# A change to a kernel

A Trainium2 kernel in raw Bass. Each change is traced through the code before it is run; then its result is given, and at the end why.

## The inputs

The reference program's inputs, by name, type and shape:

~~~text
x: float32 [32, 112, 320]
ctx_2048: float32 [32, 375, 512]
fside_S_0: float32 [112]
L0_xattn_Wq: float32 [320, 320]
L0_xattn_Wk: float32 [320, 512]
L0_xattn_Wv: float32 [320, 512]
L0_xattn_Wk_ip: float32 [320, 512]
L0_xattn_Wv_ip: float32 [320, 512]
L0_xattn_Wo: float32 [320, 320]
L0_xattn_bo: float32 [320]
L1_xattn_W_q: float32 [320, 320]
L1_xattn_W_k: float32 [512, 320]
L1_xattn_W_v: float32 [512, 320]
L1_xattn_W_k_ip: float32 [512, 320]
L1_xattn_W_v_ip: float32 [512, 320]
L1_xattn_W_out: float32 [320, 320]
L1_xattn_b_out: float32 [320]
~~~

## The kernel

This version passes the check below. Parts that the changes do not touch are left out, as marked.

~~~python
from contextlib import ExitStack
import concourse.bass as bass
from concourse import mybir
from concourse.alu_op_type import AluOpType as ALU
B, S, C, T, E = 32, 112, 320, 375, 512
H, D = 20, 16
TEXT0, TEXT1, NIP = 77, 371, 4
KW = 384
GH, NG = 4, 5
QW = GH * S
FV0, FV1 = D + 1, D + 1 + NIP
ROWS = [128, 128, 115]
PV_PARTS = [((0, 1), (2,), (3, 4)), ((0, 1, 2, 3), (4,))]
PV_SETS = ((0, 1, 2), (3, 4))
SETS_FROM = 2
EPS2 = 1e-24
QROWS = [(0, 3), (3 * D, 2), (5 * D, 1)]
KPART = [0, 0, 0, 1, 1, 2]
HALVES = [(0, 12), (12, 20)]
MT = [(0, 0), (128, 0), (192, 64)]
NI = B * NIP
GO = [0, T - NIP, T - NIP + 243]
TEXT_TILE = 3
QUAD = 4
KST_FIRST = [2, 0, 3, 1, 4, 5, 0, 1]
NT, NIT = QUAD * TEXT0, T - TEXT0
class Order:
    def __init__(self):
        self.stages, self.nth, self.many = [], {}, {}
        self.ring, self.slot, self.freed = {}, {}, {}
    def add(self, kind, *key):
        self.many[kind] = self.many.get(kind, 0) + 1
        self.nth[kind, key] = self.many[kind]
        self.stages.append((kind, key))
    def at(self, kind, *key):
        return self.nth[kind, key]
    def share(self, buffer, slots, what, signal, value):
        ends = self.ring.setdefault(buffer, [])
        self.slot[buffer, what] = len(ends) % slots
        self.freed[buffer, what] = ends[len(ends) - slots] if len(ends) >= slots else None
        ends.append((signal, value))
    def borrow(self, buffer, slots, what):
        ends = self.ring.get(buffer, [])
        self.slot[buffer, what] = len(ends) % slots
        self.freed[buffer, what] = ends[len(ends) - slots] if len(ends) >= slots else None
def stage_order():
# ... lines 47 to 49 left out
    def in_bank(what, signal, value):
        o.share("R", 3, what, signal, value)
    def flush():
        now = later[:]
        later.clear()
        for stage in now:
            o.add(*stage)
    def warm(bank, n):
        key = (o.many.get("warm", 0), bank, n)
        o.add("warm", *key)
        if bank == "R":
            o.borrow("R", 3, ("warm",) + key)
    def keys(b, l, m):
        o.add("k", b, l, m)
        in_bank(("k", b, l, m), "k_rem", o.at("k", b, l, m))
        o.share("rem", 2, ("k", b, l, m), "k_low", o.at("k", b, l, m))
    def text_keys(n):
        first = n // QUAD * QUAD + QUAD
        if n % QUAD and first < B:
            keys(first, "t", n % QUAD - 1)
            if n % QUAD == 3 and first + QUAD < B:
                o.add("text_ctx", first + QUAD)
    def queries(b, l):
        o.add("q", b, l)
        in_bank(("q", b, l), "q_rem", o.at("q", b, l))
    def text_values(b):
        o.add("v_mm", b, 0, TEXT_TILE)
        in_bank(("v", b, 0, TEXT_TILE), "v_copied", o.at("v_mm", b, 0, TEXT_TILE))
        flush()
        o.add("v", b, 0, TEXT_TILE)
# ... lines 80 to 122 left out
    def maxima(b, l, between):
        for h in range(0, H, 5):
            for h0, wide in ((h, True), (h + 3, False)):
                o.add("s_max", b, l, h0, wide)
                if wide:
                    o.share("ST", 1, ("s_max", b, l, h0), "s_max_read", o.at("s_max", b, l, h0, wide))
                else:
                    for part in ("PV", "NS"):
                        o.share(part, 1, ("s_max", b, l, h0), "s_max_read", o.at("s_max", b, l, h0, wide))
                between()
        return m_rows(b, l)
    def m_rows(b, l):
        yield
        o.add("m_T", b, l)
        in_bank(("m_T", b, l), "m_hi", o.at("m_T", b, l))
        yield
        o.add("m_split", b, l)
    def scores(b, l, g):
        n = uses[0]
        uses[0] += 1
        o.add("scores", b, l, g, n)
        if l == 0:
            o.share("ST", 1, ("scores", n), "p_whole", n + 1)
        return n
# ... lines 147 to 160 left out
    def groups0(b, between):
        prev = None
        for g in range(NG + 1):
            n = scores(b, 0, g) if g < NG else None
            between(g)
            if g in (3, 5):
                turn(b, 0, g // 2 - 1)
            if g:
                o.add("pv0", b, g - 1, prev)
                o.share("PV", 1, ("pv", prev), "pv_read", prev + 1)
            prev = n
    def turn(b, l, part):
        o.add("pvT", b, l, part)
        in_bank(("pvT", b, l, part), "pvT_read", o.at("pvT", b, l, part))
# ... lines 175 to 210 left out
        yield
        o.add("x1_T", b)
        in_bank(("x1_T", b), "x1_T_copied", o.at("x1_T", b))
        yield
        queries(b, 1)
    def finish1(b):
        o.add("v_ip", b)
        o.add("ns_copy", b)
        yield
        o.add("ns_T", b)
        in_bank(("ns_T", b), "d_bound", b + 1)
        yield
        o.add("fuse", b)
        yield
        o.add("ip_softmax", b)
        yield
        o.add("ip_T", b)
        in_bank(("ip_T", b), "ip_T_copied", o.at("ip_T", b))
        yield
        o.add("ip_mm", b)
        in_bank(("ip_mm", b), "ip_added", o.at("ip_mm", b))
        yield
        o.add("o_T", b, 1)
        in_bank(("o_T", b, 1), "o_T_copied", o.at("o_T", b, 1))
        yield
        o.add("o_mm", b, 1)
        in_bank(("o_mm", b, 1), "x_added", o.at("o_mm", b, 1))
        o.add("out", b)
    def take(pieces, n):
        for _ in range(n):
            next(pieces, None)
# ... lines 242 to 291 left out
    def among():
        n = next(gaps)
        if n:
            warm("R", n)
# ... lines 296 to 302 left out
    for b in range(B + 1):
# ... lines 304 to 306 left out
        first, last = iter(()), iter(())
        def among0(g):
            take(rows1, 1)
            if not b and g == 2:
                o.add("k_stack", 1, 0, 0)
            if not b and g == 3:
                o.add("ctx", 2)
            take(pieces, 1 if b + 1 < B and (b or g < 4) else 0)
            if g < 2:
                flush()
        def among1(g, end):
            if g or not end:
                take(first, 1)
            if b + 1 == B and g == 0 and not end:
                warm("NS", 9)
            if g == 0 and b + 1 < B:
                take(pieces, 1)
            if end and g == 2 and b < B:
                o.add("k_stack", b, 1, 0)
# ... lines 326 to 359 left out
        if b + 1 < B:
            o.add("xn", b + 1)
        if b and b + 2 < B:
            o.add("ctx", b + 2)
        if not b:
            o.add("text_rest", 1)
        count = [0]
        rows0 = iter(())
        def between():
            count[0] += 1
            if count[0] > 9:
                take(rows0, 1)
            if count[0] in (1, 2, 3, 5, 7, 9, 10):
                take(last, 1)
            if count[0] in (2, 4, 6, 8, 11, 12, 14, 16):
                take(pieces, 1)
            if not b and count[0] > 9:
                warm("R", (4, 0, 2, 3, 2, 3, 3)[count[0] - 10])
            if b + 1 == B:
                warm("R", 2)
        if b + 1 < B:
            rows0 = maxima(b + 1, 0, between)
            take(rows0, 1)
        if b + 1 == B:
            take(pieces, 4)
        if b < B:
            rows1 = maxima(b, 1, between)
            take(rows1, 1)
        if b + 1 == B:
            take(rows1, 9)
        take(rows0, 9)
        for n in (17, 0, 0, 2, 5, 3, 0):
            take(last, 1)
            if n and b == B:
                warm("R", n)
        take(pieces, 99)
    return o
class Waiter:
    def __init__(self, engine):
        self.engine, self.passed = engine, {}
    def wait_ge(self, sem, value):
        if self.passed.get(sem.name, 0) < value:
            self.passed[sem.name] = value
            self.engine.wait_ge(sem, value)
class Steps:
    def __init__(self):
        self.n = 0
    def one(self):
        self.n += 1
        return 1
def xattn_two_layers(nc, a, out):
    fp32, f32r, bf16 = mybir.dt.float32, mybir.dt.float32r, mybir.dt.bfloat16
    ACT, X = mybir.ActivationFunctionType, mybir.AxisListType.X
    ctx = ExitStack()
    with ctx:
        def sb(name, shape, dt=fp32):
            return ctx.enter_context(nc.sbuf_tensor(name, shape, dt))
        def pb(name, shape, dt=fp32):
            return ctx.enter_context(nc.psum_tensor(name, shape, dt))
        def sem(name):
            return ctx.enter_context(nc.semaphore(name))
        kd = [nc.dram_tensor(f"k_split{l}", [B, 3, C, T], bf16, kind="Internal").ap() for l in range(2)]
        qd = [nc.dram_tensor(f"q_split{l}", [B, 3, C, S], bf16, kind="Internal").ap() for l in range(2)]
        vipd = nc.dram_tensor("v_ip", [B * NIP, C], fp32, kind="Internal").ap()
# ... lines 424 to 434 left out
        Qs = [sb(f"Qs{i}", [102, H, S], bf16) for i in range(2)]
# ... lines 436 to 466 left out
        m1 = sb("m1", [S, H])
        mrem = sb("mrem", [2 * H, S])
        ms = sb("ms", [2 * H, 3, S], bf16)
        sip = [sb(f"sip{i}", [S, H, NIP]) for i in range(2)]
        num = sb("num", [S, H, NIP])
        zs = sb("zs", [S, H])
        zq = sb("zq", [S, H])
        d2 = sb("d2", [S, H])
        fus = [sb(f"fus{i}", [S, H, NIP]) for i in range(2)]
        sm = [sb(f"sm{i}", [S, H]) for i in range(3)]
# ... lines 477 to 495 left out
        vipf = pvt_all[:, 0:C]
        ST = pb("ST", [128, 3, 512])
        PN = pb("PN", [128, 2, 512])
        PV, NS = PN[:, 0, :], PN[:, 1, :]
        R = [pb(f"R{i}", [128, 512]) for i in range(3)]
        k_mm, k_hi, k_rem, k_mid, k_mid_act, k_low, k_ready = (
            sem(n) for n in ("k_mm", "k_hi", "k_rem", "k_mid", "k_mid_act", "k_low", "k_ready"))
        q_mm, q_hi, q_rem, q_mid, q_low = (sem(n) for n in ("q_mm", "q_hi", "q_rem", "q_mid", "q_low"))
        v_mm, v_copied = (sem(n) for n in ("v_mm", "v_copied"))
        c_hi, c_low, c_image, wk_hi, wk_low, c_pads = (
            sem(n) for n in ("c_hi", "c_low", "c_image", "wk_hi", "wk_low", "c_pads"))
        g_mm, g_hi, g_lo, g4_scaled, w4_copied = (sem(n) for n in ("g_mm", "g_hi", "g_lo", "g4_scaled", "w4_copied"))
        s_max_mm, s_max_read, m_T, m_hi, m_low = (
            sem(n) for n in ("s_max_mm", "s_max_read", "m_T", "m_hi", "m_low"))
        s_mm, p_whole, p_round, w_made = (sem(n) for n in ("s_mm", "p_whole", "p_round", "w_made"))
        pv_mm, pv_read, pvT, pvT_read, o_added = (sem(n) for n in ("pv_mm", "pv_read", "pvT", "pvT_read", "o_added"))
        y_mm, w_times_y, ns_added, ns_mm, ns_read, ns_T = (
            sem(n) for n in ("y_mm", "w_times_y", "ns_added", "ns_mm", "ns_read", "ns_T"))
        d_bound, d_root, fused, fus_less, ip_exp, ip_weights, ip_T, ip_T_copied, ip_mm, ip_added, num_read = (
            sem(n) for n in ("d_bound", "d_root", "fused", "fus_less", "ip_exp", "ip_weights", "ip_T", "ip_T_copied",
                             "ip_mm", "ip_added", "num_read"))
        o_T, o_T_copied, o_mm, x_added, x1_T, x1_T_copied = (
            sem(n) for n in ("o_T", "o_T_copied", "o_mm", "x_added", "x1_T", "x1_T_copied"))
        kip_mm, kip_hi, kip_rem, kip_mid, kip_low = (sem(n) for n in ("kip_mm", "kip_hi", "kip_rem", "kip_mid", "kip_low"))
        vip_mm, vip_copied, nip_mm, nip_max, nip_root, csq_made, ones_set, vbd_made = (
            sem(n) for n in ("vip_mm", "vip_copied", "nip_mm", "nip_max", "nip_root", "csq_made", "ones_set", "vbd_made"))
        pads_set, pool_set, oT_ones, v_mask, wv_hi, wv_low = (
            sem(n) for n in ("pads_set", "pool_set", "oT_ones", "v_mask", "wv_hi", "wv_low"))
        act_step, dve_step, pool_step = (sem(n) for n in ("act_step", "dve_step", "pool_step"))
        freed_by = {"k_rem": k_rem, "k_low": k_low, "q_rem": q_rem, "v_copied": v_copied, "g_lo": g_lo,
                    "m_hi": m_hi, "w_times_y": w_times_y, "o_T_copied": o_T_copied, "x_added": x_added,
                    "x1_T_copied": x1_T_copied, "d_bound": d_bound, "ip_T_copied": ip_T_copied, "ip_added": ip_added,
                    "kip_rem": kip_rem, "vip_copied": vip_copied, "nip_max": nip_max, "s_max_read": s_max_read,
                    "p_whole": p_whole, "p_round": p_round, "pv_read": pv_read, "pvT_read": pvT_read, "ns_read": ns_read}
# ... lines 530 to 535 left out
        d_m = [sem(f"d_m{i}") for i in range(2)]
# ... lines 537 to 541 left out
        at, slot = o.at, o.slot
        def k_width(key):
            return {"t": NT, 1: TEXT1}.get(key[1], NIT)
        def k_rows(key):
            b, l, m = key
            return ((0, 0, 64), (1, 64, 128)) if l is None or (l, m) == ("t", 2) else ((0 if l == "t" else l, 0, 128),)
        nk = {key: n - 1 for (kind, key), n in o.nth.items() if kind == "k"}
        def staged(j):
            return KST_FIRST[j] if j < len(KST_FIRST) else j % 2
        kw_count, kw_after, kws_of = {}, {}, {}
        for key, j in nk.items():
            parts = [range(key[0], key[0] + 1)]
            if key[1] == "t":
                parts = [range(1), range(1, 2), range(2, QUAD)] if j < len(KST_FIRST) else [range(key[0], key[0] + QUAD)]
            for l_, _, _ in k_rows(key):
                i = staged(j)
                for part in parts:
                    kw_count[l_, i] = kw_count.get((l_, i), 0) + 16 * len(part)
                    for b in part:
                        kws_of.setdefault((b, l_), {})[i] = kw_count[l_, i]
                kw_after.setdefault(j, []).append((d_kw[l_][i], kw_count[l_, i]))
        kst_before, last_in = {}, {}
        for j in range(len(nk)):
            kst_before[j], last_in[staged(j)] = last_in.get(staged(j)), j
        def free(w, buffer, what):
            if o.freed[buffer, what]:
                signal, value = o.freed[buffer, what]
                w.wait_ge(freed_by[signal], value)
        def context(b):
            return ctx_raw if b else ctx_raw0
        def rows(name):
            return a[name].rearrange("(k e) c -> e k c", e=128)
        def p0_place(g):
            return (p32[0][:], p32[1][:], w2[0], w2[1], p32[0][:])[g]
        def pv0_place(g):
            return ((PV, 0), (PV, 2 * S), (NS, 0), (PV, 0), (PV, 2 * S))[g]
        def v_place(l, t):
            if t == TEXT_TILE:
                return V0t, TEXT0
            n = (119 if l == 0 else 115) if t == 2 else 128
            return (V0 if l == 0 else V1)[0:n, t], n
        k_odd = {}
        for key, j in nk.items():
            k_odd[key] = sum(1 for i in nk.values() if i <= j and i % 2 == j % 2)
        def tensor(e):
            w = Waiter(e)
            for kind, key in o.stages:
# ... lines 589 to 718 left out
                elif kind == "s_max":
                    b, l, h0, wide = key
                    n, to = (3, ST) if wide else (2, PN)
                    w.wait_ge(d_kr[l][0 if h0 + n <= HALVES[0][1] else 1], 96 * (b + 1))
                    w.wait_ge(d_qr[l], 48 * (b + 1))
                    if wide:
# ... lines 725 to 730 left out
                    h = h0 + n - 1
                    e.matmul(to[0:S, n - 1, 0:T], Qs[l][0:96, h, :], Ks[l][0:96, h, 0:T], start=True,
                             stop=True).then_inc(s_max_mm, 1)
                elif kind == "m_T":
                    b, l = key
                    n = 2 * H if l == 0 else H
                    free(w, "R", ("m_T", b, l))
                    w.wait_ge(s_max_read, 8 * at("m_T", b, l))
                    e.transpose(R[slot["R", ("m_T", b, l)]][0:n, 0:S], (m0, m1)[l][:], ident[0:S, 0:S]).then_inc(m_T, 1)
                elif kind == "scores":
                    b, l, g, n = key
                    m = 102 if l == 0 else 100
                    w.wait_ge(d_m[l], (96, 48)[l] * (b + 1))
                    free(w, "ST", ("scores", n))
                    for u in range(3):
                        for h in range(GH):
                            if u < 2 or h < GH - 1:
                                e.matmul(ST[:, u, S * h:S * h + S], Ks[l][0:m, GH * g + h, 128 * u:128 * u + 128],
                                         Qs[l][0:m, GH * g + h, :], start=True, stop=True)
                    h = GH * g + GH - 1
                    e.matmul(ST[:, 2, S * GH - S:S * GH], Ks[l][0:m, h, 256:384], Qs[l][0:m, h, :], start=True,
                             stop=True).then_inc(s_mm, 1)
                elif kind == "pv0":
                    b, g, n = key
                    p = p32[n % 2]
# ... lines 756 to 899 left out
        def vector(e):
            w, own = Waiter(e), Steps()
            def tt(to, x, y, op):
                return e.tensor_tensor(to, x, y, op)
            def stt(to, x, s, y, op0, op1):
                return e.scalar_tensor_tensor(out=to, in0=x, scalar=s, in1=y, op0=op0, op1=op1)
            for kind, key in o.stages:
# ... lines 907 to 952 left out
                elif kind == "key_weights":
                    i, = key
                    for k in range(4):
                        w.wait_ge(wk_hi, 4 * i + k + 1)
                        tt(wkl[i][:, k, :], wkraw[i][:, k, :], wkh[i][:, k, :].bitcast(fp32), ALU.subtract).then_inc(wk_low, 1)
                elif kind == "weights":
                    l, = key
                    raw = (wkip, wvip, wv0raw)[l]
                    w.wait_ge(wv_hi, at("weights", l))
                    tt(wvl[l][:], raw, wvh[l][:].bitcast(fp32), ALU.subtract).then_inc(wv_low, 1)
                elif kind == "weights_done":
                    w.wait_ge(d_vw, 16)
                elif kind == "g":
# ... lines 966 to 970 left out
                    if t == 2:
                        lo.then_inc(dve_step, own.one())
                        r, made = R[slot["R", ("g", b, t)]], own.n
                        tt(g4[0:n, 2, :], r[0:n, T + 1:T + 1 + NIP], g4[0:n, 2, :], ALU.add).then_inc(dve_step, own.one())
                        w.wait_ge(dve_step, made)
                        lo_ = Gl[0:n, q:q + n]
                        tt(lo_, r[0:n, 0:n], lo_.bitcast(fp32), ALU.add)
                        w.wait_ge(dve_step, own.n)
                        tt(g4[0:n, 2, :], r[0:n, n:n + NIP], g4[0:n, 2, :], ALU.add).then_inc(g_lo, 1)
                        continue
                    if gw > n:
                        lo = tt(Gl[0:n, q + n:q + gw], ps[:, n:gw], Gh[0:n, q + n:q + gw].bitcast(fp32), ALU.subtract)
                    lo.then_inc(g_lo, 1)
                elif kind == "q":
# ... lines 985 to 988 left out
                    if i > 1:
                        w.wait_ge(q_low, i - 1)
                    stt(qrem[:], ps, 0.25, qst[:, :, 0, :], ALU.mult, ALU.subtract).then_inc(q_rem, 1)
                    w.wait_ge(q_rem, i)
                    e.tensor_copy(qst[:, :, 1, :], qrem[:]).then_inc(q_mid, 1)
                elif kind == "s_max":
                    b, l, h0, wide = key
                    n, to = (3, ST) if wide else (2, PN)
                    w.wait_ge(s_max_mm, at("s_max", *key))
                    if h0 == 0 and ("m_T", (b - 1, l)) in o.nth:
                        w.wait_ge(m_T, at("m_T", b - 1, l))
                    if l == 0:
                        e.reduce_max(m0[:, h0:h0 + n], to[0:S, 0:n, 0:TEXT0], X)
                        e.reduce_max(m0[:, H + h0:H + h0 + n], to[0:S, 0:n, TEXT0:T], X).then_inc(s_max_read, 1)
                    else:
                        if b >= 2:
                            w.wait_ge(fused, b - 1)
                        e.reduce_max(m1[:, h0:h0 + n], to[0:S, 0:n, 0:TEXT1], X)
                        e.tensor_copy(sip[b % 2][:, h0:h0 + n, :], to[0:S, 0:n, TEXT1:T]).then_inc(s_max_read, 1)
                elif kind == "p_round":
                    n, = key
                    k = at("p_round", n)
                    w.wait_ge(p_round, k)
                    w.wait_ge(c_low, 4 * min(B, (k - 1) // NG + 3))
                    for m in range(2):
                        for signal, value in kw_after[nk[0, "t", m]]:
                            w.wait_ge(signal, value)
                    if k > 2:
                        w.wait_ge(ns_mm, k - 2)
                    stt(w2[n % 2], p32[n % 2][:], 2.0, pr[n % 2][:].bitcast(fp32), ALU.mult, ALU.subtract).then_inc(w_made, 1)
                elif kind == "y":
                    b, g, n = key
                    k = at("p_round", n)
                    for j in range(3):
# ... lines 1023 to 1025 left out
                        wj = w2[n % 2][0:nj, QW * j:QW * j + QW]
                        tt(wj, R[slot["R", ("y", n, j)]][0:nj, 0:QW], wj, ALU.mult).then_inc(w_times_y, 1)
                elif kind == "pvT":
                    b, l, part = key
# ... lines 1030 to 1035 left out
                    if l == 0:
# ... lines 1037 to 1041 left out
                        if b >= 2:
                            w.wait_ge(o_T, at("o_T", b - 2, 1))
                        e.reciprocal(z, ps[:, :, D:D + 1]).then_inc(dve_step, own.one())
                        w.wait_ge(dve_step, own.n)
                        tt(acc[:, 0:nb, :], ps[:, :, 0:D], z.to_broadcast([S, nb, D]), ALU.mult).then_inc(pvT_read, 1)
                        w.wait_ge(pvT_read, i)
                        halves = acc[:, 0:nb, :].rearrange("p (g c h) d -> p g c (h d)", c=2, h=GH)
                        tt(o_sum[:, c0:c0 + D * nb // 2].rearrange("p (g f) -> p g f", f=GH * D), halves[:, :, 0, :],
                           halves[:, :, 1, :], ALU.add).then_inc(o_added, 1)
                    else:
                        h0 = 4 * GH * part
                        if b:
                            w.wait_ge(num_read, b)
                            w.wait_ge(o_T, at("o_T", b - 1, 1))
                        w.wait_ge(o_T, at("o_T", min(b + 1, B - 1), 0))
                        e.reciprocal(z, ps[:, :, D:D + 1]).then_inc(dve_step, own.one())
                        e.tensor_copy(zs[:, h0:h0 + nb].unsqueeze(2), ps[:, :, D:D + 1])
                        e.tensor_copy(num[:, h0:h0 + nb, :], ps[:, :, D + 1:FV1])
                        w.wait_ge(dve_step, own.n)
                        tt(o_sum[:, D * h0:D * h0 + D * nb].rearrange("p (h d) -> p h d", d=D), ps[:, :, 0:D],
                           z.to_broadcast([S, nb, D]), ALU.mult).then_inc(pvT_read, 1)
                elif kind == "o_mm":
                    b, l = key
                    r, x_ = R[slot["R", ("o_mm", b, l)]], x1[b % 2]
                    w.wait_ge(o_mm, at("o_mm", b, l))
                    if l == 0:
                        w.wait_ge(d_xn, 16 * (b + 1))
                        if b >= 2:
                            w.wait_ge(d_out[b % 2], 16 * (b // 2))
                        tt(x_[:], r[0:S, 0:C], xn[:], ALU.add).then_inc(x_added, 1)
                    else:
                        w.wait_ge(x1_T, b + 1)
                        tt(x_[:], r[0:S, 0:C], x_[:], ALU.add).then_inc(x_added, 1)
                elif kind == "ns_T":
                    b, = key
                    w.wait_ge(pvT_read, at("pvT", b, 1, 1))
                    tt(zq[:], zs[:], zs[:], ALU.mult).then_inc(dve_step, own.one())
                    w.wait_ge(ns_T, b + 1)
                    w.wait_ge(dve_step, own.n)
                    stt(d2[:].rearrange("p (g h) -> p g h", h=GH), zq[:].rearrange("p (g h) -> p g h", h=GH), EPS2 / 2,
                        R[slot["R", ("ns_T", b)]][0:S, 0:128].rearrange("p (h g) -> p g h", g=32)[:, 0:NG], ALU.mult,
                        ALU.max).then_inc(d_bound, 1)
                elif kind == "fuse":
                    b, = key
                    f0, f1 = fus
                    w.wait_ge(d_root, b + 1)
                    e.reciprocal(sm[0][:], d2[:]).then_inc(dve_step, own.one())
                    w.wait_ge(dve_step, own.n)
                    tt(f1[:], num[:], sm[0][:].unsqueeze(2).to_broadcast([S, H, NIP]), ALU.mult).then_inc(num_read, 1)
                    w.wait_ge(num_read, b + 1)
                    tt(f0[:], f1[:], sip[b % 2][:], ALU.add).then_inc(fused, 1)
                    w.wait_ge(fused, b + 1)
                    e.reduce_max(sm[1][:], f0[:], X).then_inc(dve_step, own.one())
                    w.wait_ge(dve_step, own.n)
                    tt(f1[:], f0[:], sm[1][:].unsqueeze(2).to_broadcast([S, H, NIP]), ALU.subtract).then_inc(fus_less, 1)
                elif kind == "ip_softmax":
                    b, = key
                    f0, f1 = fus
                    w.wait_ge(ip_exp, b + 1)
                    e.reduce_sum(sm[1][:], f0[:], X).then_inc(dve_step, own.one())
                    w.wait_ge(dve_step, own.n)
                    e.reciprocal(sm[2][:], sm[1][:]).then_inc(dve_step, own.one())
                    w.wait_ge(dve_step, own.n)
                    if b:
                        w.wait_ge(ip_T, b)
                    w.wait_ge(d_load["small"], 48)
                    stt(f1[:], f0[:], side[:, 0:1], sm[2][:].unsqueeze(2).to_broadcast([S, H, NIP]), ALU.mult,
                        ALU.mult).then_inc(ip_weights, 1)
                elif kind == "ip_mm":
                    b, = key
                    w.wait_ge(ip_mm, b + 1)
                    tt(o_sum[:], R[slot["R", ("ip_mm", b)]][0:S, 0:C], o_sum[:], ALU.add).then_inc(ip_added, 1)
        def scalar(e):
            w = Waiter(e)
            def copy(to, x, scale=1.0):
                return e.activation(to, x, ACT.Copy, scale=scale)
            for kind, key in o.stages:
                if kind == "start":
                    w.wait_ge(pool_set, 1)
                elif kind == "split":
# ... lines 1122 to 1126 left out
                    for k in range(4):
                        copy(ch[b % 2][:, k, 0:T], context(b)[:, k, :]).then_inc(c_hi, 1)
                elif kind == "key_weights":
                    i, = key
                    w.wait_ge(d_load[("wkip0", "wk1")[i]], 16)
                    for k in range(4):
                        copy(wkh[i][:, k, :], wkraw[i][:, k, :]).then_inc(wk_hi, 1)
                elif kind == "k":
                    b, l, m = key
# ... lines 1136 to 1138 left out
                    if kst_before[j] is not None:
                        for signal, value in kw_after[kst_before[j]]:
                            w.wait_ge(signal, value)
                    if key == (0, "t", 2):
                        w.wait_ge(c_low, 4)
                    copy(s[:, 0, 0:n], r[:, 0:n]).then_inc(k_hi, 1)
                    if j % 2 == 0:
                        w.wait_ge(k_rem, j + 1)
                        copy(s[:, 1, 0:n], rem[slot["rem", ("k",) + key]][:, 0:n]).then_inc(k_mid_act, 1)
                elif kind == "image_keys":
                    for m in range(3):
                        w.wait_ge(kip_mm, m + 1)
                        copy(kip[:, m, 0, :], R[slot["R", ("image_keys", m)]][:, 0:NI]).then_inc(kip_hi, 1)
                elif kind == "image_values":
                    nv = ninv[:].rearrange("p b n -> p (b n)")
# ... lines 1154 to 1158 left out
                elif kind == "v_mask":
                    w.wait_ge(d_load["mip"], 16)
                    for signal, value in kw_after[5]:
                        w.wait_ge(signal, value)
                elif kind == "weights":
                    l, = key
                    w.wait_ge(d_load[("wvip0", "wv1", "wv0")[l]], 16)
                    copy(wvh[l][:], (wkip, wvip, wv0raw)[l]).then_inc(wv_hi, 1)
                elif kind == "weights_done":
                    w.wait_ge(wv_low, 3)
                    w.wait_ge(d_vw, 16)
                elif kind == "v":
# ... lines 1171 to 1175 left out
                    if b:
                        w.wait_ge(pv_mm, pv_nth["pv1" if l else "pv0", b - 1])
                    copy(to[:, :, 0:D], ps, scale).then_inc(v_copied, 1)
                elif kind == "g":
                    b, t = key
# ... lines 1181 to 1187 left out
                    if gw > n:
                        copy(Gh[0:n, q + n:q + gw], ps[:, n:gw])
                    copy(g4[0:n, t, :], ps[:, gw:gw + NIP]).then_inc(g_hi, 1)
                elif kind == "w4":
                    b, = key
                    w.wait_ge(g4_scaled, b + 1)
                    if b:
                        w.wait_ge(pv_mm, pv_nth["pv1", b - 1])
                    copy(V1[:, :, :, D + 1:FV1], g4[:].unsqueeze(2).to_broadcast([128, 3, H, NIP])).then_inc(w4_copied, 1)
                elif kind == "q":
                    b, l = key
                    ps = R[slot["R", ("q",) + key]][:, 0:384].rearrange("p (m q) -> p m q", m=3)[:, :, 0:S]
                    i = at("q", b, l)
                    w.wait_ge(q_mm, i)
                    if i > 1:
                        w.wait_ge(d_qw[q_before[key][1]], 48 * (q_before[key][0] + 1))
                    copy(qst[:, :, 0, :], ps, 0.25).then_inc(q_hi, 1)
                elif kind == "m_T":
                    b, l = key
                    n, i = 2 * H if l == 0 else H, at("m_T", b, l)
                    r = R[slot["R", ("m_T", b, l)]]
                    w.wait_ge(m_T, i)
                    if i > 1:
                        w.wait_ge(d_m[m_before[key][1]], (96, 48)[m_before[key][1]] * (m_before[key][0] + 1))
                    copy(mrem[0:n, :], r[0:n, 0:S], -1.0)
                    copy(ms[0:n, 0, :], r[0:n, 0:S], -1.0).then_inc(m_hi, 1)
                elif kind == "scores":
                    b, l, g, n = key
                    st = ST[:, :, 0:QW]
                    to = p32[n % 2][:]
                    w.wait_ge(s_mm, n + 1)
                    if l == 0 and b < SETS_FROM:
                        if n >= 2:
                            w.wait_ge(pv_mm, n - 1)
                    elif l == 0:
                        to = p0_place(g)
# ... lines 1224 to 1228 left out
                    else:
                        w.wait_ge(pv_mm, n - min(g, 1))
                        if g > 1:
                            w.wait_ge(w_made, NG * b + g - 1)
                    e.activation(to.rearrange("p (u q) -> p u q", u=3), st, ACT.Exp).then_inc(p_whole, 1)
                elif kind == "pv0_set":
                    b, which, first = key
# ... lines 1236 to 1239 left out
                    if which == 0:
                        w.wait_ge(pvT, at("pvT", b - 1, 0, 1))
                        w.wait_ge(pv_mm, first + 3)
                        copy(pvt[0][:, 2, :], NS[:, 0:2 * S]).then_inc(pv_read, 1)
                elif kind in ("pv0", "pv1"):
                    b, g, n = key
# ... lines 1246 to 1250 left out
                    elif l:
                        for signal, value in kw_after[nk[0, "t", 2]]:
                            w.wait_ge(signal, value)
                    copy(pvt[l][:, g, :], PV[:, 0:(2 - l) * S]).then_inc(pv_read, 1)
                elif kind == "p_round":
                    n, = key
                    k = at("p_round", n)
                    if k > 2:
                        w.wait_ge(y_mm, 3 * (k - 2))
                        w.wait_ge(w_made, k - 2)
                    e.activation(pr[n % 2][:].rearrange("p (u q) -> p u q", u=3), ST[:, :, 0:QW], ACT.Exp).then_inc(p_round, 1)
                elif kind == "o_T":
                    b, l = key
# ... lines 1264 to 1272 left out
                    copy(oT[:, 0:2, :], r[:, 0:2 * S].rearrange("p (k q) -> p k q", k=2))
                    copy(oT[0:64, 2, :], r[0:64, 2 * S:3 * S]).then_inc(o_T_copied, 1)
                elif kind == "x1_T":
                    b, = key
# ... lines 1277 to 1279 left out
                    copy(x1T[:, 0:2, 0:S], r[:, 0:2 * S].rearrange("p (k q) -> p k q", k=2))
                    copy(x1T[0:64, 2, 0:S], r[0:64, 2 * S:3 * S]).then_inc(x1_T_copied, 1)
                elif kind == "ns_copy":
                    b, = key
                    w.wait_ge(ns_mm, NG * (b + 1))
                    if b:
                        w.wait_ge(ns_T, b)
                    copy(nss[:], NS[:, 0:S]).then_inc(ns_read, 1)
                    e.preload_act_table(ACT.Sqrt)
                elif kind == "ns_T":
                    b, = key
                    w.wait_ge(d_bound, b + 1)
                    e.activation(d2[:], d2[:], ACT.Sqrt, scale=2.0).then_inc(d_root, 1)
                    e.preload_act_table(ACT.Exp)
                elif kind == "fuse":
                    b, = key
                    w.wait_ge(fus_less, b + 1)
                    e.activation(fus[0][:], fus[1][:], ACT.Exp).then_inc(ip_exp, 1)
                elif kind == "ip_T":
                    b, = key
                    w.wait_ge(ip_T, b + 1)
                    if b:
                        w.wait_ge(ip_mm, b)
                    copy(prT[:], R[slot["R", ("ip_T", b)]][0:H * NIP, 0:S]).then_inc(ip_T_copied, 1)
        def gpsimd(e):
            w, own = Waiter(e), Steps()
            def less(to, x, y):
                return e.tensor_tensor(to, x, y, ALU.subtract)
            for kind, key in o.stages:
                if kind == "w4":
# ... lines 1310 to 1312 left out
                    e.tensor_tensor(g4[:], g4[:], ninv[:, b, :].unsqueeze(1).to_broadcast([128, 3, NIP]),
                                    ALU.mult).then_inc(g4_scaled, 1)
                elif kind == "start":
                    for i in range(2):
# ... lines 1317 to 1329 left out
                elif kind == "k":
# ... lines 1331 to 1338 left out
                    if key in ready_nth:
# ... lines 1340 to 1342 left out
                        w.wait_ge(kip_low, 3)
                        e.tensor_copy(s[r0:128, :, n:n + NIP], kip[r0:128, mk, :, NIP * b:NIP * b + NIP]).then_inc(k_ready, 1)
                        w.wait_ge(k_ready, ready_nth[key])
                elif kind == "split":
# ... lines 1347 to 1379 left out
        def sync(e):
            w = Waiter(e)
            def load(name):
                simple = {"wk0": (wkt[:], rows("wk0")), "wkip0": (wkraw[0], rows("wkip0")), "cip": (cip, rows("cip")),
                          "wkip1": (wkip, rows("wkip1")), "wq0": (wq[0][:], rows("wq0")), "mip": (mip[:], a["mip"]),
                          "ident": (ident[:], a["ident"]), "wvip1": (wvip, rows("wvip1")), "wk1": (wkraw[1], rows("wk1")),
                          "wv0": (wv0raw, rows("wv0")), "wvip0": (wkip, rows("wvip0")), "wo0": (wo[0][:], rows("wo0")),
                          "wq1": (wq[1][:], rows("wq1")), "wo1": (wo[1][:], rows("wo1")), "wv1": (wvip, rows("wv1"))}
                e.dma_start(*simple[name]).then_inc(d_load[name], 16)
            for kind, key in o.stages:
# ... lines 1390 to 1449 left out
                elif kind == "k":
# ... lines 1451 to 1456 left out
                    for l_, r0, r1 in k_rows(key):
                        if l == "t":
                            for i in range(1 if j < len(KST_FIRST) else QUAD):
                                e.dma_start(kd[l_][b + i][:, c0:c0 + r1 - r0, 0:TEXT0].rearrange("a r t -> r a t"),
                                            kst[staged(j)][r0:r1, :, TEXT0 * i:TEXT0 * i + TEXT0]).then_inc(
                                                d_kw[l_][staged(j)], 16)
                        else:
                            t0 = 0 if l == 1 else TEXT0
                            e.dma_start(kd[l_][b][:, c0:c0 + r1 - r0, t0:T].rearrange("a r t -> r a t"),
                                        kst[staged(j)][r0:r1, :, 0:T - t0]).then_inc(d_kw[l_][staged(j)], 16)
                elif kind == "text_rest":
                    for m in range(3):
                        j = nk[0, "t", m]
                        for l, r0, r1 in k_rows((0, "t", m)):
                            for i in (range(1, 2), range(2, QUAD))[key[0]]:
                                e.dma_start(kd[l][i][:, 128 * m:128 * m + r1 - r0, 0:TEXT0].rearrange("a r t -> r a t"),
                                            kst[staged(j)][r0:r1, :, TEXT0 * i:TEXT0 * i + TEXT0]).then_inc(
                                                d_kw[l][staged(j)], 16)
                elif kind == "k_stack":
                    b, l, part = key
                    h0, h1 = HALVES[part]
                    for i, value in kws_of[b, l].items():
                        w.wait_ge(d_kw[l][i], value)
                    if b:
                        w.wait_ge(s_mm, s_nth[b - 1, l, 2 if part == 0 else 4])
                    for g in range(6):
                        e.dma_start(Ks[l][D * g:D * g + D, h0:h1, 0:T],
                                    kd[l][b, KPART[g], D * h0:D * h1, :].rearrange("(h d) t -> d h t", d=D)).then_inc(
                                        d_kr[l][part], 16)
                elif kind == "q":
                    b, l = key
                    w.wait_ge(q_low, at("q", b, l))
                    for m, (c0, r0) in enumerate(MT):
                        e.dma_start(qd[l][b][:, c0 + r0:c0 + 128, :].rearrange("a r q -> r a q"),
                                    qst[r0:128, m, :, :]).then_inc(d_qw[l], 16)
                elif kind == "q_stack":
                    b, l = key
                    w.wait_ge(d_qw[l], 48 * (b + 1))
                    if b:
                        w.wait_ge(s_mm, s_nth[b - 1, l, 4])
                    for r0, parts in QROWS:
                        e.dma_start(Qs[l][r0:r0 + D * parts, :, :],
                                    qd[l][b, 0:parts].rearrange("a (d h) q -> (a d) h q", d=D)).then_inc(d_qr[l], 16)
                elif kind == "m_split":
                    b, l = key
                    w.wait_ge(m_low, at("m_split", b, l))
                    if b:
                        w.wait_ge(s_mm, s_nth[b - 1, l, 4])
                    for c in range(2 if l == 0 else 1):
                        for u in range(3):
                            r0 = 96 + 3 * c + u
                            e.dma_start(Qs[l][r0:r0 + 1, :, :], ms[H * c:H * c + H, u, :]).then_inc(d_m[l], 16)
                elif kind == "v_ip":
                    b, = key
                    w.wait_ge(d_vw, 16)
                    if b:
                        w.wait_ge(ip_mm, b)
                    e.dma_start(vbd[:], vipd[NIP * b:NIP * b + NIP, :].rearrange("(a n) c -> a n c", a=1).to_broadcast(
                        [H, NIP, C])).then_inc(d_v, 16)
                elif kind == "out":
                    b, = key
                    w.wait_ge(x_added, at("o_mm", b, 1))
                    e.dma_start(out[b], x1[b % 2][:]).then_inc(d_out[b % 2], 16)
            w.wait_ge(d_out[0], 16 * (B // 2))
            w.wait_ge(d_out[1], 16 * (B // 2))
        pv_nth, s_nth, ready_nth, q_before, m_before = {}, {}, {}, {}, {}
        q_last, m_last = None, None
        for kind, key in o.stages:
# ... lines 1525 to 1542 left out
def kernel(**inputs):
# ... lines 1544 to 1550 left out
    wk1 = g["L1_xattn_W_k"]
    def padded(w, *below):
        o = np.zeros((384, C), np.float32)
        o[0:C] = w
        for r in below:
            o[C] = r
        return o
    def by_dimension(w):
        return w.reshape(C, H, D).transpose(0, 2, 1).reshape(C, C)
    xT = np.zeros((384, B * S + 16), np.float32)
    xT[0:C, 0:B * S] = x.reshape(B * S, C).T
    kones0 = np.zeros((6, KW), ml_dtypes.bfloat16)
    kones0[0:3, 0:TEXT0] = 1
    kones0[3:6, TEXT0:KW] = 1
    kones1 = np.ones((4, KW), ml_dtypes.bfloat16)
    kones1[3, 0:TEXT1] = 0
    kones1[3, TEXT1:KW] = -1e30
    sel = np.zeros((128, NG, NG), np.float32)
    for i in range(NG):
        sel[:, i, i] = 1
    mip = np.ones((128, 1), np.float32)
    mip[0:TEXT0] = 0
    bmask = np.zeros((H, NIP, H, D), ml_dtypes.bfloat16)
    for h in range(H):
        bmask[h, :, h, :] = 1
    arrays = {
# ... lines 1577 to 1597 left out
    a = {k[3:]: nc.dram_tensor(k, v.shape, mybir.dt.from_np(v.dtype), kind="ExternalInput").ap() for k, v in arrays.items()}
    out = nc.dram_tensor("out_0", (B, S, C), mybir.dt.float32, kind="ExternalOutput").ap()
# ... lines 1600 to 1602 left out
~~~

## The check

Each version is built for the chip and then run in the instruction-level simulator with its race detector on. The run must end, and the outputs must be finite and agree with the reference within bounds. A version can fail by a data race, a semaphore race, a deadlock, NaN or inf, wrong values, a read of memory that it has not written, or a refusal by the build. The simulator fills memory that was never written with NaN and refuses most reads of bytes that still belong to an earlier tile.

## Change 1, to the kernel above

~~~diff
--- before.py
+++ after.py
@@ -220,10 +220,9 @@
         o.add("ns_T", b)
         in_bank(("ns_T", b), "d_bound", b + 1)
         yield
-        o.add("fuse", b)
-        yield
-        o.add("ip_softmax", b)
-        yield
+        for step in ("root_inverse", "sem", "fuse", "fuse_max", "fuse_less", "ip_sum", "ip_inverse", "ip_softmax"):
+            o.add(step, b)
+            yield
         o.add("ip_T", b)
         in_bank(("ip_T", b), "ip_T_copied", o.at("ip_T", b))
         yield
@@ -369,9 +368,11 @@
             count[0] += 1
             if count[0] > 9:
                 take(rows0, 1)
-            if count[0] in (1, 2, 3, 5, 7, 9, 10):
+            if b + 1 == B:
+                take(last, (0, 1, 5, 3, 0, 1, 0, 1, 0, 1, 1)[count[0]])
+            elif count[0] != 13:
                 take(last, 1)
-            if count[0] in (2, 4, 6, 8, 11, 12, 14, 16):
+            if count[0] in ((2, 3, 5, 6, 8, 11, 13, 15) if 0 < b < B - 1 else (2, 4, 6, 8, 11, 12, 14, 16)):
                 take(pieces, 1)
             if not b and count[0] > 9:
                 warm("R", (4, 0, 2, 3, 2, 3, 3)[count[0] - 10])
@@ -388,7 +389,7 @@
         if b + 1 == B:
             take(rows1, 9)
         take(rows0, 9)
-        for n in (17, 0, 0, 2, 5, 3, 0):
+        for n in (17, 0, 0, 0, 0, 0, 0, 0, 0, 2, 5, 3, 0):
             take(last, 1)
             if n and b == B:
                 warm("R", n)
@@ -505,8 +506,8 @@
         c_hi, c_low, c_image, wk_hi, wk_low, c_pads = (
             sem(n) for n in ("c_hi", "c_low", "c_image", "wk_hi", "wk_low", "c_pads"))
         g_mm, g_hi, g_lo, g4_scaled, w4_copied = (sem(n) for n in ("g_mm", "g_hi", "g_lo", "g4_scaled", "w4_copied"))
-        s_max_mm, s_max_read, m_T, m_hi, m_low = (
-            sem(n) for n in ("s_max_mm", "s_max_read", "m_T", "m_hi", "m_low"))
+        s_max_mm, s_max_read, sip_read, m_T, m_hi, m_low = (
+            sem(n) for n in ("s_max_mm", "s_max_read", "sip_read", "m_T", "m_hi", "m_low"))
         s_mm, p_whole, p_round, w_made = (sem(n) for n in ("s_mm", "p_whole", "p_round", "w_made"))
         pv_mm, pv_read, pvT, pvT_read, o_added = (sem(n) for n in ("pv_mm", "pv_read", "pvT", "pvT_read", "o_added"))
         y_mm, w_times_y, ns_added, ns_mm, ns_read, ns_T = (
@@ -514,6 +515,8 @@
         d_bound, d_root, fused, fus_less, ip_exp, ip_weights, ip_T, ip_T_copied, ip_mm, ip_added, num_read = (
             sem(n) for n in ("d_bound", "d_root", "fused", "fus_less", "ip_exp", "ip_weights", "ip_T", "ip_T_copied",
                              "ip_mm", "ip_added", "num_read"))
+        root_inverted, ip_max, ip_summed, ip_inverted = (
+            sem(n) for n in ("root_inverted", "ip_max", "ip_summed", "ip_inverted"))
         o_T, o_T_copied, o_mm, x_added, x1_T, x1_T_copied = (
             sem(n) for n in ("o_T", "o_T_copied", "o_mm", "x_added", "x1_T", "x1_T_copied"))
         kip_mm, kip_hi, kip_rem, kip_mid, kip_low = (sem(n) for n in ("kip_mm", "kip_hi", "kip_rem", "kip_mid", "kip_low"))
@@ -563,10 +566,16 @@
         kst_before, last_in = {}, {}
         for j in range(len(nk)):
             kst_before[j], last_in[staged(j)] = last_in.get(staged(j)), j
+        image_reads = [0]
+        for kind, key in o.stages:
+            if kind == "s_max":
+                image_reads.append(image_reads[-1] + key[1])
         def free(w, buffer, what):
             if o.freed[buffer, what]:
                 signal, value = o.freed[buffer, what]
                 w.wait_ge(freed_by[signal], value)
+                if signal == "s_max_read" and image_reads[value]:
+                    w.wait_ge(sip_read, image_reads[value])
         def context(b):
             return ctx_raw if b else ctx_raw0
         def rows(name):
@@ -740,7 +749,7 @@
                 elif kind == "scores":
                     b, l, g, n = key
                     m = 102 if l == 0 else 100
-                    w.wait_ge(d_m[l], (96, 48)[l] * (b + 1))
+                    w.wait_ge(d_m[l], 48 * (b + 1))
                     free(w, "ST", ("scores", n))
                     for u in range(3):
                         for h in range(GH):
@@ -1001,10 +1010,7 @@
                         e.reduce_max(m0[:, h0:h0 + n], to[0:S, 0:n, 0:TEXT0], X)
                         e.reduce_max(m0[:, H + h0:H + h0 + n], to[0:S, 0:n, TEXT0:T], X).then_inc(s_max_read, 1)
                     else:
-                        if b >= 2:
-                            w.wait_ge(fused, b - 1)
-                        e.reduce_max(m1[:, h0:h0 + n], to[0:S, 0:n, 0:TEXT1], X)
-                        e.tensor_copy(sip[b % 2][:, h0:h0 + n, :], to[0:S, 0:n, TEXT1:T]).then_inc(s_max_read, 1)
+                        e.reduce_max(m1[:, h0:h0 + n], to[0:S, 0:n, 0:TEXT1], X).then_inc(s_max_read, 1)
                 elif kind == "p_round":
                     n, = key
                     k = at("p_round", n)
@@ -1081,27 +1087,42 @@
                     stt(d2[:].rearrange("p (g h) -> p g h", h=GH), zq[:].rearrange("p (g h) -> p g h", h=GH), EPS2 / 2,
                         R[slot["R", ("ns_T", b)]][0:S, 0:128].rearrange("p (h g) -> p g h", g=32)[:, 0:NG], ALU.mult,
                         ALU.max).then_inc(d_bound, 1)
+                elif kind == "root_inverse":
+                    b, = key
+                    w.wait_ge(d_root, b + 1)
+                    e.reciprocal(sm[0][:], d2[:]).then_inc(root_inverted, 1)
+                elif kind == "sem":
+                    b, = key
+                    f1 = fus[1]
+                    w.wait_ge(root_inverted, b + 1)
+                    tt(f1[:], num[:], sm[0][:].unsqueeze(2).to_broadcast([S, H, NIP]), ALU.mult).then_inc(num_read, 1)
                 elif kind == "fuse":
                     b, = key
                     f0, f1 = fus
-                    w.wait_ge(d_root, b + 1)
-                    e.reciprocal(sm[0][:], d2[:]).then_inc(dve_step, own.one())
-                    w.wait_ge(dve_step, own.n)
-                    tt(f1[:], num[:], sm[0][:].unsqueeze(2).to_broadcast([S, H, NIP]), ALU.mult).then_inc(num_read, 1)
                     w.wait_ge(num_read, b + 1)
+                    w.wait_ge(sip_read, 8 * (b + 1))
                     tt(f0[:], f1[:], sip[b % 2][:], ALU.add).then_inc(fused, 1)
+                elif kind == "fuse_max":
+                    b, = key
                     w.wait_ge(fused, b + 1)
-                    e.reduce_max(sm[1][:], f0[:], X).then_inc(dve_step, own.one())
-                    w.wait_ge(dve_step, own.n)
+                    e.reduce_max(sm[1][:], fus[0][:], X).then_inc(ip_max, 1)
+                elif kind == "fuse_less":
+                    b, = key
+                    f0, f1 = fus
+                    w.wait_ge(ip_max, b + 1)
                     tt(f1[:], f0[:], sm[1][:].unsqueeze(2).to_broadcast([S, H, NIP]), ALU.subtract).then_inc(fus_less, 1)
+                elif kind == "ip_sum":
+                    b, = key
+                    w.wait_ge(ip_exp, b + 1)
+                    e.reduce_sum(sm[1][:], fus[0][:], X).then_inc(ip_summed, 1)
+                elif kind == "ip_inverse":
+                    b, = key
+                    w.wait_ge(ip_summed, b + 1)
+                    e.reciprocal(sm[2][:], sm[1][:]).then_inc(ip_inverted, 1)
                 elif kind == "ip_softmax":
                     b, = key
                     f0, f1 = fus
-                    w.wait_ge(ip_exp, b + 1)
-                    e.reduce_sum(sm[1][:], f0[:], X).then_inc(dve_step, own.one())
-                    w.wait_ge(dve_step, own.n)
-                    e.reciprocal(sm[2][:], sm[1][:]).then_inc(dve_step, own.one())
-                    w.wait_ge(dve_step, own.n)
+                    w.wait_ge(ip_inverted, b + 1)
                     if b:
                         w.wait_ge(ip_T, b)
                     w.wait_ge(d_load["small"], 48)
@@ -1208,7 +1229,7 @@
                     r = R[slot["R", ("m_T", b, l)]]
                     w.wait_ge(m_T, i)
                     if i > 1:
-                        w.wait_ge(d_m[m_before[key][1]], (96, 48)[m_before[key][1]] * (m_before[key][0] + 1))
+                        w.wait_ge(d_m[m_before[key][1]], 48 * (m_before[key][0] + 1))
                     copy(mrem[0:n, :], r[0:n, 0:S], -1.0)
                     copy(ms[0:n, 0, :], r[0:n, 0:S], -1.0).then_inc(m_hi, 1)
                 elif kind == "scores":
@@ -1291,7 +1312,14 @@
                     w.wait_ge(d_bound, b + 1)
                     e.activation(d2[:], d2[:], ACT.Sqrt, scale=2.0).then_inc(d_root, 1)
                     e.preload_act_table(ACT.Exp)
-                elif kind == "fuse":
+                elif kind == "s_max" and key[1] == 1:
+                    b, l, h0, wide = key
+                    n, to = (3, ST) if wide else (2, PN)
+                    w.wait_ge(s_max_mm, at("s_max", *key))
+                    if b >= 2:
+                        w.wait_ge(fused, b - 1)
+                    copy(sip[b % 2][:, h0:h0 + n, :], to[0:S, 0:n, TEXT1:T]).then_inc(sip_read, 1)
+                elif kind == "fuse_less":
                     b, = key
                     w.wait_ge(fus_less, b + 1)
                     e.activation(fus[0][:], fus[1][:], ACT.Exp).then_inc(ip_exp, 1)
@@ -1502,10 +1530,10 @@
                     w.wait_ge(m_low, at("m_split", b, l))
                     if b:
                         w.wait_ge(s_mm, s_nth[b - 1, l, 4])
-                    for c in range(2 if l == 0 else 1):
-                        for u in range(3):
-                            r0 = 96 + 3 * c + u
-                            e.dma_start(Qs[l][r0:r0 + 1, :, :], ms[H * c:H * c + H, u, :]).then_inc(d_m[l], 16)
+                    rn = 2 - l
+                    for u in range(3):
+                        r0 = 96 + rn * u
+                        e.dma_start(Qs[l][r0:r0 + rn, :, :], ms[0:H * rn, u, :]).then_inc(d_m[l], 16)
                 elif kind == "v_ip":
                     b, = key
                     w.wait_ge(d_vw, 16)
@@ -1560,8 +1588,8 @@
     xT = np.zeros((384, B * S + 16), np.float32)
     xT[0:C, 0:B * S] = x.reshape(B * S, C).T
     kones0 = np.zeros((6, KW), ml_dtypes.bfloat16)
-    kones0[0:3, 0:TEXT0] = 1
-    kones0[3:6, TEXT0:KW] = 1
+    kones0[0:6:2, 0:TEXT0] = 1
+    kones0[1:6:2, TEXT0:KW] = 1
     kones1 = np.ones((4, KW), ml_dtypes.bfloat16)
     kones1[3, 0:TEXT1] = 0
     kones1[3, TEXT1:KW] = -1e30
~~~

### Trace

1. Hunks in order.
- `finish1`: stages `fuse` and `ip_softmax` become eight stages; the generator yields 13 times instead of 7.
- `between`: new take counts for `last` and `pieces`; a tuple of 11 entries indexed by `count[0]` when `b + 1 == B`.
- Tail loop: 13 takes of `last` instead of 7.
- New semaphores `sip_read`, `root_inverted`, `ip_max`, `ip_summed`, `ip_inverted`.
- `image_reads` and `free`: an extra wait on `sip_read` when ST, PV or NS is freed by `s_max_read`.
- Tensor `scores`: the `d_m` wait becomes `48 * (b + 1)` for both layers.
- Vector `s_max`, layer 1: the copy into `sip` and the wait on `fused` leave; `reduce_max` now increments `s_max_read`.
- Vector fuse chain: split by stage; touches `sm`, `fus`, `num`, `sip`.
- Scalar `m_T`: the `d_m` wait becomes 48 per batch.
- Scalar: new `s_max` stage for layer 1 reads ST or PN and writes `sip`; the Exp moves to stage `fuse_less`.
- Sync `m_split`: three DMAs of `rn = 2 - l` rows into `Qs[l]`.
- Host: `kones0` rows interleaved.

2. The moved copy, its waits. Tensor writes `to[0:S, n - 1, 0:T]` and increments `s_max_mm`. Vector runs `w.wait_ge(s_max_mm, at("s_max", *key))`, then `e.reduce_max(m1[:, h0:h0 + n], to[0:S, 0:n, 0:TEXT1], X)`. Scalar runs the same wait with the same value, then `copy(sip[b % 2][:, h0:h0 + n, :], to[0:S, 0:n, TEXT1:T])`. Both reads are ordered after the matmuls, so neither is a read of unwritten PSUM.

3. Banks. ST is `[128, 3, 512]` fp32: 512 × 4 = 2048 bytes per index, one bank each. PN holds two banks. For b = 0, l = 1, h0 = 0, wide: vector reads columns 0 to 370 (bytes 0 to 1483) of the three ST banks on partitions 0 to 111; scalar reads columns 371 to 374 (bytes 1484 to 1499) of the same three banks on the same partitions, quadrants 0 to 3. For h0 = 3, narrow, both read the two PN banks. The same pair recurs for h0 = 5, 8, 10, 13, 15, 18, and for every batch up to 31.

4. Does any line order the scalar read against the vector read?
- Scalar side: `s_max_mm`, and `w.wait_ge(fused, b - 1)` for b ≥ 2. For b = 0 and 1 only `s_max_mm` is waited on. `fused` at b − 1 is the fuse of batch b − 2, a vector instruction from before this stage; it says nothing of this `reduce_max`. There is no wait on `s_max_read`.
- Vector side: `s_max_mm`, and `m_T` of batch b − 1 when h0 = 0. The only vector wait on `sip_read` is `8 * (b + 1)` in `fuse`, which comes after all eight reductions of batch b. For the first stage (0, 1, 0) no `fuse` has been issued.
- Earlier waits on either engine belong to earlier stages, so they cannot depend on this stage's read by the other engine.
- `free` waits on both semaphores, but it holds only the next user of the banks.

The Trainium skill, "PSUM — Partial Sum Buffer", states that two engines on one bank and quadrant at once raise a collision error, ScalarE read against VectorE read included, even at disjoint columns. In the passing version both reads sat on the vector queue. Now two engines are released by one increment onto the same banks with nothing between them: a PSUM bank conflict, present in all 256 layer-1 `s_max` stages.

5. `image_reads` and `free`. Entry v counts the layer-1 stages among the first v `s_max` stages, and `value` is the ordinal of a stage. `s_max_read` rises once per stage, `sip_read` once per layer-1 stage, each from one engine whose queue is strict FIFO by the same page. After the eight stages of batch 0, layer 1, the count is 8; at the end it is 256. The next writer that calls `free` waits for both readers. Part of the tensor `s_max` lines and most of the other callers are left out.

6. `sip` hazards. Write after read: the copy for batch b into `sip[b % 2]` waits `fused ≥ b − 1`, the add of batch b − 2 that read that slot. Read after write: `fuse` waits `sip_read ≥ 8 * (b + 1)`: 8 for b = 0, 256 for b = 31. Operands are a PSUM source and an fp32 SBUF destination, legal for ScalarE. Both hazards close on those two waits.

7. The split chain on vector. `root_inverse` waits `d_root`; `sem` waits `root_inverted`; `fuse` waits `num_read`; `fuse_max` waits `fused`; `fuse_less` waits `ip_max`; scalar Exp waits `fus_less`; `ip_sum` waits `ip_exp`; `ip_inverse` waits `ip_summed`; `ip_softmax` waits `ip_inverted`. Each semaphore has one increment per batch and a wait at b + 1. Every removed `dve_step` wait has a named replacement, and the `own.one()` calls left together with their increments, so `own.n` still equals the `dve_step` count.

8. Take counts. `finish1` has 14 segments, the last ending with `out`. In a middle batch `between` runs 16 times, 15 of them taking `last`, so the generator is spent inside the maxima. For b = 31 only `maxima(b, 1, …)` runs: `count[0]` goes 1 to 8, inside the 11 entries, taking 1+5+3+0+1+0+1+0 = 11; the tail loop supplies the other three. For b = 32 the tail gives 13 takes. The old code gave 7 takes for 8 segments, the same shortfall of one, so one segment is taken earlier in lines 326 to 359, which are left out. Where `last` is assigned `finish1`, and what `pieces` holds, is left out as well.

9. Deadlock from the new waits? In iteration b, `last` is the finish of an earlier batch, whose copies precede it in stage order, so `fuse` waits on earlier stages. The scalar wait on `fused ≥ b − 1` also points backwards. No cycle appears in the printed lines.

10. `m_split`. Layer 0: rn = 2, rows 96:98, 98:100, 100:102 of `Qs[0]`, which has 102 rows; source `ms[0:40, u, :]`, 40 × 112 = 4480 elements, destination 2 × 20 × 112 = 4480. Row 96 + 2u takes the text maxima, row 97 + 2u the image maxima, matching `kones0[0:6:2, 0:TEXT0]` and `kones0[1:6:2, TEXT0:KW]`. Layer 1: rn = 1, rows 96, 97, 98, as before. Three DMAs of 16 give 48 per batch, equal to both changed waits. The next batch's DMAs wait `s_mm` of this batch's last group, so 48(b + 1) is met only by this batch's three. Whether the builder accepts 40 source partitions against 2 destination partitions, the Trainium skill does not say; other waits on `d_m` in left-out lines cannot be checked.

11. Weighing. The counts, slots and the row layout close. A build refusal of the two-row DMA is possible but rests on nothing printed. The unordered ScalarE and VectorE reads of the same ST and PN banks are in the printed lines, hold on every schedule, and are first met at stage (0, 1, 0). The forecast is a PSUM bank conflict reported as a data race at the scalar copy into `sip[0]` against the vector `reduce_max` into `m1`.

Verdict before the run: it fails with a data race (chance of passing: 12 in 100).

### Result

The version failed with a data race.

~~~text
PsumBankConflict: PSUM bank conflict (core 0): Activation READ(ST) and the earlier DVE READ(ST) both use PSUM bank 0, partitions 0-31, and nothing orders them: the earlier instruction is DVE instruction #107 and engine Activation is only synchronized with DVE instructions through #104.
Prior Instruction I-23957 : DVE TensorReduce wait:S[s_max_mm]>=17 out=[dt.float32@m1_set:[[20, 112], [1, 3]]] in=[dt.float32@ST_set:[[1536, 112], [512, 3], [1, 371]]] op=AluOpType.max axis=AxisListType.X  update:S[s_max_read]++1
Current Instruction I-30591 : ACT Activation wait:S[s_max_mm]>=17 out=[dt.float32@sip0_set:[[80, 112], [1, 12]]] in=[dt.float32@ST_set+371:[[1536, 112], [512, 3], [1, 4]], 0, 1, 0] func=ActivationFunctionType.Copy  update:S[sip_read]++1
~~~

## Trying a fix

Step 4 found it. Instruction I-30591 copies `ST_set+371` into `sip0_set` after only `s_max_mm` >= 17; I-23957, DVE #107, reduces the same banks after that same count. Activation is ordered only through #104. The copy needs this stage's `s_max_read` increment.

~~~diff
--- before.py
+++ after.py
@@ -1317,4 +1317,5 @@
                     n, to = (3, ST) if wide else (2, PN)
                     w.wait_ge(s_max_mm, at("s_max", *key))
+                    w.wait_ge(s_max_read, at("s_max", *key))
                     if b >= 2:
                         w.wait_ge(fused, b - 1)
~~~

`s_max_read` rises once per `s_max` stage, so the stage's ordinal names exactly its reduction, for ST and PN alike. The vector branch does not wait for this stage's `sip_read`, so no cycle arises, and `free` holds back the next matmul for both readers. The remaining risk is a bank user in left-out lines that does not call `free`, or a stage order that the new take counts break. The run has already got past the build. Chance of passing: 83 in 100.

The patched version passed the check.

The pass confirms that ordering the copy after its stage's reduction cures the fault in the simulator; the patched version was not run on a chip. It gives up only the overlap of the two reads, which the bank rule forbids. The kept `s_max_mm` wait adds no order, since the reduction has already passed it. That `free` holds the next `s_max` matmul for both readers rests on left-out lines 725 to 730.

## Why change 1 failed

The rule comes from the Trainium skill, "PSUM — Partial Sum Buffer": two engines may not use one bank and quadrant at once, read against read and disjoint columns included. Before the change both reads of an `s_max` stage sat on the vector queue, so no second engine read these banks in that stage.

A chip would be harmed whenever the two reads overlap: by that page the run ends with status 1004 and colliding readers mostly get wrong data (not run on a chip).

The trace in hindsight. The forecast was right. Step 4 decided it, with the banks and columns of step 3; the message names the pair and the stage that step 11 gave. One count in step 8 is not established: if one segment of `finish1` is also taken earlier for b = 31, then 14 − 1 − 11 = 2 segments remain for the tail loop, not "the other three"; the deciding lines are left out.

Step 8 inferred from its counts that "one segment is taken earlier", in left-out lines that it could not check. Steps 5 and 10 left most of the other callers of `free` and other waits on `d_m` open, also for left-out lines. The patched version adds one scalar wait and nothing else, so its pass settles these for the build and the simulator: the two-row DMA of step 10 builds, and the take counts, the `d_m` counts and the waits of step 9 run to the end with values within the bounds.

To carry over. When a PSUM access moves to another engine, such as a read from VectorE to ScalarE, look for every access by a different engine to the same bank and quadrant. Check that waits, direct or through other instructions, order the completion of one before the start of the other. A shared wait on the matmul does not order them, and disjoint columns of one bank and quadrant still collide.
